# A change to a kernel

A Trainium2 kernel in raw Bass. Each change is traced through the code before it is run; then its result is given, and at the end why.

## The inputs

The reference program's inputs, by name, type and shape:

~~~text
L0_attn_x: float32 [2, 1024, 512]
L0_attn_Wq: float32 [512, 512]
L0_attn_bq: float32 [512]
L0_attn_Wk: float32 [512, 512]
L0_attn_bk: float32 [512]
L0_attn_Wv: float32 [512, 512]
L0_attn_bv: float32 [512]
L0_attn_Wo: float32 [512, 512]
L0_attn_bo: float32 [512]
L0_ffn_gate_w: float32 [1792, 512]
L0_ffn_gate_su: float32 [1792, 4]
L0_ffn_gate_sv: float32 [4, 512]
L0_ffn_up_w: float32 [1792, 512]
L0_ffn_up_su: float32 [1792, 4]
L0_ffn_up_sv: float32 [4, 512]
L0_ffn_down_w: float32 [512, 1792]
L0_ffn_down_su: float32 [512, 4]
L0_ffn_down_sv: float32 [4, 1792]
L1_attn_in_proj_w: float32 [10304, 512]
L1_attn_conv_weight: float32 [6144, 4]
L1_attn_conv_bias: float32 [6144]
L1_attn_dt_bias: float32 [64]
L1_attn_A_log: float32 [64]
L1_attn_D: float32 [64]
L1_attn_norm_weight: float32 [4096]
L1_attn_out_proj_w: float32 [512, 4096]
L1_ffn_w_gate_up: float32 [2752, 512]
L1_ffn_w_down: float32 [512, 1376]
~~~

## The kernel

This version passes the check below. Parts that the changes do not touch are left out, as marked.

~~~python
from contextlib import ExitStack
import concourse.bass as bass
from concourse import mybir
ALU = mybir.AluOpType
ACT = mybir.ActivationFunctionType
AX = mybir.AxisListType
F32 = mybir.dt.float32
F32R = mybir.dt.float32r
BF16 = mybir.dt.bfloat16
B, L, D = 2, 1024, 512
P = 128
TT = L // P
KT = D // P
HALF = 512
EPS = 1e-5
NEG = -1e30
AH, HD = 32, 16
QUAD = 4
NQ = AH // QUAD
VW = HD + 1
# ... lines 21 to 26 left out
GI = HPG * MP
XT = GI // P
CT = XT + 2
UNITS = 2 * MG
CPH = HALF // P
PROJ_AT = [(0, 1), (2,), (3, 4), (5,)]
SPLIT_AT = {1: (0, 1), 2: (2,), 3: (3, 4), 4: (5,)}
W_PER_G = CT + KT + XT
PROJ_PER_B = 2 * CT * MG
START = 1
ATT, PROJ, FFN0, STEPS_DT, MAMBA, FFN1, PHASES = range(7)
POST, PRE = range(2)
def build(nc, x, w_attn, qk_bias, bv, bo, w_ffn0, lr0, lr0_const, w_ffn1,
          w_mamba, w_dt, conv_par, dt_bias, a_log, d_skip, out):
    ctx = ExitStack()
    with ctx:
        def sb(name, shape, dt=F32, stack=ctx):
            return stack.enter_context(nc.sbuf_tensor(name, shape, dt))
        def sem(name):
            return ctx.enter_context(nc.semaphore(name))
        banks = ctx.enter_context(nc.psum_tensor("banks", [P, 8, HALF], F32))
        bank = [banks[:, i, :] for i in range(8)]
        X = sb("X", [P, TT, D])
        Y = sb("Y", [P, TT, D])
# ... lines 51 to 57 left out
        after = sb("after", [P, P])
# ... lines 59 to 68 left out
        with ExitStack() as s:
            xn = sb("xn", [P, 2, D], stack=s)
        with ExitStack() as s:
            V = sb("V", [P, TT, AH, VW], stack=s)
            with ExitStack() as s2:
# ... lines 74 to 77 left out
                wqk_raw = sb("wqk_raw", [P, 2, D], stack=s2)
                wqk_hi = sb("wqk_hi", [P, 2, D], F32R, stack=s2)
                wqk_lo = sb("wqk_lo", [P, 2, D], F32R, stack=s2)
# ... lines 81 to 86 left out
                rsum = sb("rsum", [P, CPH, QUAD], stack=s2)
                with ExitStack() as s3:
                    wv_raw = sb("wv_raw", [P, KT, D], stack=s3)
                    wv_hi = sb("wv_hi", [P, KT, D], F32R, stack=s3)
                    wv_lo = sb("wv_lo", [P, KT, D], F32R, stack=s3)
                    bv_sb = sb("bv_sb", [P, D], stack=s3)
                with ExitStack() as s3:
# ... lines 94 to 100 stand in the diff
            bo_sb = sb("bo_sb", [P, D], stack=s)
        with ExitStack() as s:
            sb("under_xn_2", [P, 2, D], stack=s)
            f_raw = [sb(f"f_raw{i}", [P, 3, D], stack=s) for i in range(2)]
            f_hi = [sb(f"f_hi{i}", [P, 3, D], F32R, stack=s) for i in range(2)]
            f_lo = [sb(f"f_lo{i}", [P, 3, D], F32R, stack=s) for i in range(2)]
            f_lr = [sb(f"f_lr{i}", [RANK, 3 * P], stack=s) for i in range(2)]
            f_lrc = sb("f_lrc", [RANK, 3 * D], stack=s)
# ... lines 109 to 112 left out
        with ExitStack() as s:
# ... lines 114 to 116 left out
            with ExitStack() as s2:
                m_raw = sb("m_raw", [P, 2, D], stack=s2)
                wx_hi = sb("wx_hi", [P, CT, D], F32R, stack=s2)
                wx_lo = sb("wx_lo", [P, CT, D], F32R, stack=s2)
                wg_hi = sb("wg_hi", [P, KT, D], F32R, stack=s2)
                wg_lo = sb("wg_lo", [P, KT, D], F32R, stack=s2)
                wy_hi = sb("wy_hi", [P, XT, D], F32R, stack=s2)
                wy_lo = sb("wy_lo", [P, XT, D], F32R, stack=s2)
                cpar = sb("cpar", [P, CT * (MK + 1) + XT], stack=s2)
# ... lines 126 to 154 left out
                g_th = sb("g_th", [P, GI], stack=s2)
                yv = sb("yv", [P, GI], stack=s2)
                ss = sb("ss", [P, 1], stack=s2)
                rg = sb("rg", [P, 1], stack=s2)
                yn = sb("yn", [P, GI], stack=s2)
                yt_hi = sb("yt_hi", [P, XT, P], F32R, stack=s2)
                yt_lo = sb("yt_lo", [P, XT, P], F32R, stack=s2)
# ... lines 162 to 170 stand in the diff
        wv_in, wv_ready, v_used = sem("wv_in"), sem("wv_ready"), sem("v_used")
        wo_in, wo_ready, at_done, at_hi, at_free, o_done, o_free = (
            sem(n) for n in ("wo_in", "wo_ready", "at_done", "at_hi", "at_free", "o_done", "o_free"))
        wqk_in, wqk_ready, wqk_used = sem("wqk_in"), sem("wqk_ready"), sem("wqk_used")
        ring_done, ring_free = sem("ring_done"), sem("ring_free")
        part_hi_ready, part_lo_ready = sem("part_hi_ready"), sem("part_lo_ready")
        stacked = [sem("stacked0"), sem("stacked1")]
        ones_rows = sem("ones_rows")
        mx_ready, misc_done, misc_free = sem("mx_ready"), sem("misc_done"), sem("misc_free")
        mt_ready, mt_in = sem("mt_ready"), sem("mt_in")
        st_done = [sem("st_done0"), sem("st_done1")]
        exp_done = [sem("exp_done0"), sem("exp_done1")]
        masked = [sem("masked0"), sem("masked1")]
        pv_done, ot_ready, o_zero = sem("pv_done"), sem("ot_ready"), sem("o_zero")
        F = [{n: sem(f"{n}_{i}") for n in (
# ... lines 186 to 188 left out
        dt_w_in, dt_w_ready, dt_mm, dt_sum, dt_soft, dt_a, dt_cs, dt_exp = (
            sem(n) for n in ("dt_w_in", "dt_w_ready", "dt_mm", "dt_sum", "dt_soft", "dt_a", "dt_cs", "dt_exp"))
        m_raw_in = [sem("m_raw_in0"), sem("m_raw_in1")]
        m_hi, m_split, cpar_in = sem("m_hi"), sem("m_split"), sem("cpar_in")
        gt_ready, m_zero = sem("gt_ready"), sem("m_zero")
        proj_done, gate_done = sem("proj_done"), sem("gate_done")
        pre_ready, conv_ready, cth_ready, xbc_ready = (
            sem(n) for n in ("pre_ready", "conv_ready", "cth_ready", "xbc_ready"))
        gate_th, gate_used = sem("gate_th"), sem("gate_used")
        xtr_done, x_tm_ready = sem("xtr_done"), sem("x_tm_ready")
        bc_done, bc_ready = sem("bc_done"), sem("bc_ready")
        au_ready, d_done, decay_ready, m_ready = (sem(n) for n in ("au_ready", "d_done", "decay_ready", "m_ready"))
        pool_x = sem("pool_x")
        inter_done, inter_used, intra_done, y_ready = (
            sem(n) for n in ("inter_done", "inter_used", "intra_done", "y_ready"))
        ss_ready, rg_ready, yn_ready = sem("ss_ready"), sem("rg_ready"), sem("yn_ready")
# ... lines 205 to 211 stand in the diff
        def held(eng, semaphore, value):
            eng.wait_ge(semaphore, value)
            eng.sem_inc(held_waits, 1)
        def leave(eng, b, phase):
            eng.drain().then_inc(phase_end, 1)
        def enter(eng, b, phase):
            held(eng, phase_end, START + b * (5 * PHASES) + 5 * phase)
        STEPS = [(s, j) for s in range(2) for j in range(CPH * (s + 1))]
        PIECES = [(h, i, s, min((i + 1) * P - s * HALF, HALF), s == i // CPH)
                  for h in range(QUAD) for i in range(TT) for s in range(i // CPH + 1)]
        NS, NP = len(STEPS), len(PIECES)
        RING = 4 * (NQ // 2) + TT + NQ * NP
        STACKED = 16 * 6 * QUAD
        AHEAD = 8
# ... lines 226 to 236 stand in the diff
            for _ in range(AHEAD):
                yield "piece", *pieces.pop(0)
            for t in range(NQ):
                for n in range(NS):
                    if n == NS - AHEAD // 4 and t + 1 < NQ:
                        yield "maxima", t + 1
                    for q in range(4):
                        if q < 2:
                            yield "scores", t, n, q
                        elif n > 0:
                            yield "values", t, n - 1, q - 2
                        if pieces:
                            yield "piece", *pieces.pop(0)
                    if n == 1 and t > 0:
                        yield "turn", t - 1, 1
                    if n == 7:
                        yield "turn", t, 0
                    if t % 2 and n < 8 and n % 2 and (t + 3) // 2 < NQ // 2:
                        yield "proj", (t + 3) // 2, n // 2
                for q in range(2):
                    yield "values", t, NS - 1, q
            yield "turn", NQ - 1, 1
        ORDER = list(attention_order())
        def m_uses(last):
            uses = []
            for c in range(TT):
                s = c // CPH
                if not (last and s == 1):
                    uses += [("proj", s * CT + ft) for ft in PROJ_AT[c % CPH]]
                uses.append(("gate", c))
            return uses
        @block.sync
# ... lines 269 to 275 stand in the diff
                        held(sp, wqk_ready, b * 8 + 2 * f)
                        held(sp, part_lo_ready, b * 16 + 4 * f)
                    sp.dma_start(wqk_raw[:], w_attn[KT + 2 * f:KT + 2 * f + 2].rearrange("n p c -> p n c")
                                 ).then_inc(wqk_in, 16)
                    sp.dma_start(qk_b[:], qk_bias[f]).then_inc(wqk_in, 16)
                def stack(t):
                    f, par = t // 2, t % 2
                    held(sp, part_hi_ready, b * 16 + 4 * f + 4)
                    held(sp, part_lo_ready, b * 16 + 4 * f + 4)
                    if t >= 4:
                        held(sp, pv_done, b * (NQ * NS) + (t - 3) * NS)
                    for h in range(QUAD):
                        src = slice(HD * (QUAD * par + h), HD * (QUAD * par + h + 1))
                        for dst, which, parts in ((stack_q[f % 2], 0, (part_hi, part_hi, part_lo)),
                                                  (stack_k[f % 2], 1, (part_hi, part_lo, part_hi))):
                            for r, part in enumerate(parts):
                                at = 64 * par + HD * r
                                sp.dma_start(dst[at:at + HD, h, :].bitcast(F32),
                                             part[src, which, :].bitcast(F32)).then_inc(stacked[par], 16)
                def put_maxima(t):
                    held(sp, mt_ready, b * NQ + t + 1)
                    for r, part in ((0, mt_hi), (1, mt_lo)):
                        at = 64 * (t % 2) + ROWS + r
                        sp.dma_start(stack_q[t // 2 % 2][at:at + 1, :, :].bitcast(F32),
                                     part[:].bitcast(F32)).then_inc(mt_in, 16)
# ... lines 301 to 305 left out
                sp.dma_start(wv_raw[:], w_attn[0:KT].rearrange("n p c -> p n c")).then_inc(wv_in, 16)
# ... lines 307 to 311 left out
                held(sp, v_used, b + 1)
# ... lines 313 to 318 left out
                put_maxima(2)
                load_qk(3)
                stack(4)
                stack(5)
                put_maxima(3)
                put_maxima(4)
                stack(6)
# ... lines 326 to 335 stand in the diff
                    f = F[i]
                    def load(p, par, first):
                        t = p * 2 + par
                        if not first:
                            held(sp, f["w_ready"], (b * n + t) * 3 - 3)
                        sp.dma_start(f_raw[par][:], w[t].rearrange("m p c -> p m c")).then_inc(f[f"raw_in{par}"], 16)
                        if lowrank:
# ... lines 343 to 352 left out
                leave(sp, b, FFN0)
                enter(sp, b, STEPS_DT)
                for dst, src in ((wdt_raw[:], w_dt), (dtb[:], dt_bias), (alog[:], a_log), (dsk[:], d_skip)):
                    sp.dma_start(dst, src).then_inc(dt_w_in, 16)
                leave(sp, b, STEPS_DT)
                def m_load(g, at, use, first=False):
                    if not first:
                        held(sp, m_split, b * (MG * W_PER_G) + use - 1)
# ... lines 361 to 364 left out
                def m_group(g, last):
                    for n in range(CT, W_PER_G):
                        m_load(g, n, g * W_PER_G + n)
                    if not last:
                        for n in range(CT - 1):
                            m_load(g + 1, n, g * W_PER_G + (W_PER_G + n))
                        held(sp, conv_ready, b * PROJ_PER_B + g * (2 * CT) + 2 * CT)
                        held(sp, m_split, b * (MG * W_PER_G) + g * W_PER_G + W_PER_G)
                        sp.dma_start(cpar[:], conv_par[g + 1]).then_inc(cpar_in, 16)
                        m_load(g + 1, CT - 1, g * W_PER_G + (W_PER_G + CT - 1))
                with sp.Fori(0, MG - 1) as g:
                    m_group(g, False)
                m_group(MG - 1, True)
                leave(sp, b, MAMBA)
# ... lines 379 to 387 stand in the diff
            def three(dst, a_hi, a_lo, w_hi, w_lo, kt, first, last):
                pe.matmul(dst, a_hi(kt), w_hi(kt), start=first, stop=False)
                pe.matmul(dst, a_lo(kt), w_hi(kt), start=False, stop=False)
                return pe.matmul(dst, a_hi(kt), w_lo(kt), start=False, stop=last)
            def tokens(dst, i, w_hi, w_lo, cols=None):
                tok = slice(i * P, (i + 1) * P)
                for kt in range(KT):
# ... lines 395 to 397 left out
            def features(dst, w_hi, w_lo, s):
                tok = slice(s * HALF, (s + 1) * HALF)
# ... lines 400 to 413 left out
            def ffn(b, i, n, lowrank):
                f = F[i]
                def factor(p, par, m, first=False):
# ... lines 417 to 420 left out
                    if not (first and m < 2):
                        pe.wait_ge(f["weff"], (b * n + t) * 3 + m - 1)
                    if m < 2:
                        for k in range(KT):
                            r = pe.matmul(dst[:, k * P:(k + 1) * P],
                                          f_lrc[:, m * D + k * P:m * D + (k + 1) * P],
                                          f_lr[par][:, m * P:(m + 1) * P], start=True, stop=True,
                                          skip_group_check=True)
                    else:
                        r = pe.matmul(dst[:], f_lr[par][:, 2 * P:3 * P], f_lrc[:, 2 * D:3 * D],
                                      start=True, stop=True)
                    r.then_inc(f["lr_done"], 1)
                def gate(t, par, s, first=False):
                    if s == 0:
                        pe.wait_ge(f["w_ready"], (b * n + t) * 3 + 1)
                    if not first:
# ... lines 437 to 442 left out
                def down(t, par, i, first=False):
                    if i == 0:
                        pe.wait_ge(f["w_ready"], (b * n + t) * 3 + 3)
                    if i % CPH == 0:
                        pe.wait_ge(f["h_ready"], (b * n + t) * 2 + (i // CPH + 1))
                    for i in (i, i + 1):
                        if not (first and i < 2):
                            pe.wait_ge(f["dn_used"], (b * n + t) * TT + i - 1)
                        tok = slice(i * P, (i + 1) * P)
# ... lines 452 to 454 left out
                def step(p, par, more2, more1, first=False):
                    t = p * 2 + par
                    for q in range(4):
# ... lines 458 to 461 left out
                        down(t, par, 2 * q, first)
# ... lines 463 to 477 left out
            with pe.Fori(0, B) as b:
# ... lines 479 to 483 left out
                for what, *arg in ORDER:
# ... lines 485 to 501 left out
                    elif what == "piece":
# ... lines 503 to 505 left out
                        if n == 0:
                            pe.wait_ge(stacked[t % 2], (b * (NQ // 2) + t // 2 + 1) * STACKED)
# ... lines 508 to 517 left out
                    elif what == "maxima":
                        t, = arg
                        pe.wait_ge(mx_ready, b * NQ + t + 1)
                        pe.wait_ge(misc_free, START + b * (3 * NQ) + misc)
                        pe.transpose(bank[7][0:QUAD * TT, 0:P], mx[:, 0, :], ident[:]).then_inc(misc_done, 1)
                        misc += 1
                    elif what == "scores":
# ... lines 525 to 531 left out
                        if n == 0 and p == 0:
                            pe.wait_ge(mt_in, START + (b * NQ + t + 1) * 32)
                        pe.wait_ge(exp_done[p], START + it)
# ... lines 535 to 541 left out
                    elif what == "values":
# ... lines 543 to 546 left out
                        if j == 0 and p == 0:
                            pe.wait_ge(ot_ready, START + b * (2 * NQ) + 2 * t + s)
                        if j * P >= s * HALF:
                            pe.wait_ge(masked[p], b * (NQ * TT) + (t * TT + j + 1))
                        else:
                            pe.wait_ge(exp_done[p], START + it + 1)
# ... lines 553 to 557 left out
                        if p == 1:
                            r.then_inc(pv_done, 1)
                    elif what == "turn":
                        t, s = arg
                        pe.wait_ge(ot_ready, START + b * (2 * NQ) + 2 * t + s + 1)
                        pe.wait_ge(misc_free, START + b * (3 * NQ) + misc)
# ... lines 564 to 569 left out
                for i in range(TT + 1):
# ... lines 571 to 577 left out
                    if i > 0:
                        if i == 1:
                            pe.wait_ge(wo_ready, b + 1)
# ... lines 581 to 583 left out
                        tokens(bank[(i - 1) % 2][:], i - 1, wo_hi, wo_lo).then_inc(o_done, 1)
# ... lines 585 to 602 left out
                def bank_read(g, at, uses):
                    if at < 2:
                        pe.wait_ge(pre_ready, b * PROJ_PER_B + CT + g * (2 * CT))
                        pe.wait_ge(gate_used, START + (b * MG + g) * TT)
                        return
                    kind, n = uses[at - 2]
                    if kind == "proj":
                        pe.wait_ge(pre_ready, b * PROJ_PER_B + CT + g * (2 * CT) + (n + 1))
                    else:
                        pe.wait_ge(gate_used, START + (b * MG + g) * TT + (n + 1))
                def turn_out(it):
                    pe.wait_ge(yn_ready, START + it + 1)
# ... lines 615 to 617 left out
                def project_out(it):
                    pe.wait_ge(yt_ready, START + it + 1)
# ... lines 620 to 632 left out
                def m_group(g, first, last):
                    uses = m_uses(last)
                    at = 0
                    for c in range(TT):
# ... lines 637 to 641 left out
                        pe.wait_ge(yt_ready, START + (it if start else it - 1))
                        pe.wait_ge(x_tm_ready, START + it)
# ... lines 644 to 654 left out
                        while uses[at][0] == "proj":
# ... lines 656 to 664 left out
                            if not turned:
                                pe.wait_ge(x_tm_ready, START + it + 1)
# ... lines 667 to 670 left out
                        if not turned:
                            pe.wait_ge(x_tm_ready, START + it + 1)
# ... lines 673 to 676 left out
                        tokens(bank[at % 2][:], c, wg_hi, wg_lo).then_inc(gate_done, 1)
# ... lines 678 to 719 left out
        def _(act):
# ... lines 721 to 723 left out
            def normed_y(e):
                for i in range(TT):
                    if i % CPH == 0:
                        act.wait_ge(rstd_ready[POST], e * 2 + i // CPH + 1)
                    act.activation(Y[:, i, :], Y[:, i, :], ACT.Identity, scale=rstd[:, POST, i:i + 1],
                                   bias=shift[:, POST, i:i + 1]).then_inc(y_normed, 1)
            def normed_x(e):
                for i in range(TT + 1):
                    if i < TT:
                        if i % CPH == 0:
                            act.wait_ge(rstd_ready[PRE], e * 2 + i // CPH + 1)
                        if i >= 2:
                            act.wait_ge(xt_done, e * TT + i - 1)
                        act.activation(xn[:, i % 2, :], X[:, i, :], ACT.Identity, scale=rstd[:, PRE, i:i + 1],
                                       bias=shift[:, PRE, i:i + 1]).then_inc(xn_ready, 1)
# ... lines 739 to 759 left out
            with act.Fori(0, B) as b:
# ... lines 761 to 763 left out
                for what, *arg in ORDER:
                    if what == "proj":
                        f, use = arg
                        which, s = use // 2, use % 2
                        if use == 0:
                            act.wait_ge(wqk_in, (b * (NQ // 2) + f + 1) * 32)
                        if use == 0 and f > 0:
                            act.wait_ge(stacked[0], (b * (NQ // 2) + f) * STACKED)
                            act.wait_ge(stacked[1], (b * (NQ // 2) + f) * STACKED)
# ... lines 773 to 776 left out
                    elif what in ("piece", "values_in"):
                        ring += 1
                    elif what == "scores":
# ... lines 780 to 782 left out
                        it = b * (NQ * NS) + (t * NS + n)
                        if p == 0 and (t > 0 or n >= 2):
                            act.wait_ge(pv_done, it - 1)
                        act.wait_ge(st_done[p], it + 1)
                        act.activation(probs[n % 2][:, 2 * p:2 * p + 2, 0:w], banks[:, 2 * p:2 * p + 2, 0:w],
                                       ACT.Exp, scale=1.0 / HD ** 0.5).then_inc(exp_done[p], 1)
                leave(act, b, ATT)
                enter(act, b, PROJ)
# ... lines 791 to 793 left out
                leave(act, b, PROJ)
                normed_y(b * 4 + 0)
                normed_x(b * 4 + 1)
                enter(act, b, FFN0)
                ffn(b, 0, NF0)
                leave(act, b, FFN0)
                normed_y(b * 4 + 1)
                normed_x(b * 4 + 2)
                enter(act, b, STEPS_DT)
                def split_hi(dst, n, g):
                    act.wait_ge(m_raw_in[n % 2], (b * (MG * W_PER_G // 2) + g * (W_PER_G // 2) + n // 2) * 16 + 16)
                    raw = m_raw[:, n % 2, :]
                    if n >= CT + KT:
                        col = CT * (MK + 1) + (n - CT - KT)
                        act.activation(raw, raw, ACT.Copy, scale=cpar[:, col:col + 1])
                        act.drain()
                    act.copy(dst, raw).then_inc(m_hi, 1)
                held(act, cpar_in, (b * MG + 1) * 16)
                for n in range(2):
                    split_hi(wx_hi[:, n, :], n, 0)
# ... lines 814 to 817 left out
                act.drain()
                act.activation(dt_abs[:], dt_abs[:], ACT.Exp, scale=-1.0)
                act.drain()
                act.activation(dt_sp[:], dt_abs[:], ACT.Ln, bias=ones[:, 0:1]).then_inc(dt_soft, 1)
                for n in range(2, CT):
                    split_hi(wx_hi[:, n, :], n, 0)
# ... lines 824 to 827 left out
                leave(act, b, STEPS_DT)
                def before_conv(src, pi, n, s, first=False):
                    ft, par = n % CT, n % 2
                    act.drain()
                    act.wait_ge(proj_done, pi + 1)
                    if not first:
                        act.wait_ge(xbc_ready, pi - 1)
                    act.copy(pre[par][:, 0:MK - 1], carry[:, ft, :] if s else zeros[:, 0:MK - 1])
                    act.copy(pre[par][:, MK - 1:], src)
                    if not s:
                        act.copy(carry[:, ft, :], src[:, HALF - MK + 1:HALF])
                    o = ft * (MK + 1)
                    act.activation(conv[par][:], src, ACT.Identity, scale=cpar[:, o + MK - 1:o + MK],
# ... lines 841 to 847 left out
                    act.copy(yt_hi[:], turned(bank[2])).then_inc(yt_hi_ready, 1)
                def decay_exp(it):
                    act.wait_ge(d_done, START + it + 1)
                    act.wait_ge(intra_done, START + it)
                    act.activation(decay[:].rearrange("p (a h) l -> p a (h l)", a=2), banks[:, 4:6, :], ACT.Exp
                                   ).then_inc(decay_ready, 1)
                def m_group(g, first, last):
# ... lines 855 to 874 stand in the diff
                            if n == CT:
                                held(act, cpar_in, (b * MG + g + 2) * 16)
                            s1 = 1 if n < CT else 0
                            before_conv(bank[at % 2], p0 + n, n, s1)
# ... lines 879 to 884 stand in the diff
                                conv_tanh(p0 + n, n, s1)
                            at += 1
                        if start:
# ... lines 888 to 893 stand in the diff
                        at += 1
                        act.wait_ge(y_ready, START + it + 1)
                        act.activation(bank[7], yv[:], ACT.Square, accum_out=ss[:]).then_inc(ss_ready, 1)
                        if c == 0:
                            act.wait_ge(mo_done, START + it)
                            for k in range(2):
                                split_hi(wy_hi[:, k, :], CT + KT + k, g)
                        if not last:
                            if c == TT - 1:
                                for k in range(2):
                                    split_hi(wg_hi[:, k, :], CT + k, g + 1)
                            for ft in SPLIT_AT.get(c, ()):
                                act.wait_ge(proj_done, b * PROJ_PER_B + g * (2 * CT) + (CT + ft + 1))
                                split_hi(wx_hi[:, ft, :], ft, g + 1)
# ... lines 908 to 913 left out
                for k in range(KT):
                    split_hi(wg_hi[:, k, :], CT + k, 0)
                enter(act, b, MAMBA)
# ... lines 917 to 921 left out
                leave(act, b, MAMBA)
                normed_y(b * 4 + 2)
                normed_x(b * 4 + 3)
                enter(act, b, FFN1)
                ffn(b, 1, NF1)
                leave(act, b, FFN1)
                normed_y(b * 4 + 3)
# ... lines 929 to 935 stand in the diff
                    own = slice(h * CPH, (h + 1) * CPH)
# ... lines 937 to 942 stand in the diff
                        dve.bn_aggr(mv[:, kind, i, :], stats[:, kind, i, :])
                    dve.drain()
                    dve.tensor_scalar(neg_mean[:, kind, own], mv[:, kind, own, 0], -1.0, None, ALU.mult)
                    dve.tensor_scalar(var_eps[:, kind, own], mv[:, kind, own, 1], EPS, None, ALU.add)
                    dve.drain().then_inc(var_ready[kind], 1)
            def norm_lo(e):
# ... lines 949 to 952 left out
            def ffn(b, i, n, lowrank):
# ... lines 954 to 959 left out
                def hidden(t, par, s):
                    it = (b * n + t) * 2 + s
                    dve.drain()
# ... lines 963 to 965 left out
                def hidden_lo(t, par, s):
                    dve.wait_ge(f["hi_done"], (b * n + t) * 2 + s + 1)
                    cols = slice(s * HALF, (s + 1) * HALF)
# ... lines 969 to 988 left out
                for s in range(2):
                    hidden(0, 0, s)
                    dve.drain()
                    hidden_lo(0, 0, s)
                held(dve, f["y_zero"], b + 1)
                with dve.Fori(0, (n - 2) // 2) as p:
                    for par in range(2):
                        step(p, par, True, True)
# ... lines 997 to 1004 stand in the diff
                dve.memset(V[:, :, :, HD:VW], 1.0)
                ring, misc, mx_turned = 0, 0, 0
                for what, *arg in ORDER:
                    if what == "proj":
                        f, use = arg
                        which, cols = use // 2, slice(use % 2 * HALF, (use % 2 + 1) * HALF)
# ... lines 1011 to 1015 left out
                        dve.drain().then_inc(ring_free, 1)
                        ring += 1
                    elif what == "values_in":
# ... lines 1019 to 1025 left out
                        if i == TT - 1:
                            dve.drain().then_inc(v_used, 1)
                        ring += 1
                    elif what == "piece":
                        t, n = arg
                        h, i, s, cols, _ = PIECES[n]
                        if n == 0 and t > 0:
                            dve.wait_ge(misc_done, b * (3 * NQ) + mx_turned)
                        dve.wait_ge(ring_done, b * RING + ring + 1)
                        dve.tensor_reduce(mx[:, s, h * TT + i:h * TT + i + 1], bank[4 + ring % 2][:, 0:cols],
                                          AX.X, ALU.max).then_inc(ring_free, 1)
                        ring += 1
                    elif what == "maxima":
                        t, = arg
                        dve.drain()
                        m0, m1 = (mx[:, q, :].rearrange("p (h i) -> p h i", i=TT)[:, :, CPH:TT] for q in range(2))
# ... lines 1042 to 1044 left out
                        dve.wait_ge(misc_done, b * (3 * NQ) + misc)
                        dve.wait_ge(mt_in, START + (b * NQ + t) * 32)
                        src = bank[7][0:QUAD * TT, 0:P]
                        dve.tensor_scalar(mt_hi[:], src, -1.0, None, ALU.mult)
                        dve.drain()
                        dve.scalar_tensor_tensor(out=mt_lo[:], in0=src, scalar=-1.0, in1=mt_hi[:].bitcast(F32),
                                                 op0=ALU.mult, op1=ALU.subtract
                                                 ).then_inc(mt_ready, 1)
                        dve.drain().then_inc(misc_free, 1)
                    elif what == "values":
                        t, n, p = arg
                        s, j = STEPS[n]
                        if p == 1 and j == CPH * (s + 1) - 1:
                            dve.wait_ge(pv_done, b * (NQ * NS) + (t * NS + n) + 1)
                            dve.tensor_copy(ot[:], bank[6]).then_inc(ot_ready, 1)
                    elif what == "turn":
                        t, s = arg
                        misc += 1
                        dve.wait_ge(misc_done, b * (3 * NQ) + misc)
                        o = bank[7].rearrange("p (k h r) -> p k h r", k=CPH, h=QUAD)
                        dve.reciprocal(rsum[:], o[:, :, :, HD])
                        dve.drain()
                        cols = slice(t * QUAD * HD, (t + 1) * QUAD * HD)
                        dst = Y[:, s * CPH:(s + 1) * CPH, cols].rearrange("p k (h d) -> p k h d", d=HD)
                        dve.tensor_tensor(dst, o[:, :, :, 0:HD],
                                          rsum[:].unsqueeze(3).broadcast_to([P, CPH, QUAD, HD]), ALU.mult
                                          ).then_inc(misc_free, 1)
                leave(dve, b, ATT)
                enter(dve, b, PROJ)
                dve.wait_ge(wo_in, b * 32 + 32)
                for i in range(TT + 1):
                    if i < TT:
                        dve.wait_ge(at_hi, b * TT + i + 1)
                        tok = slice(i * P, (i + 1) * P)
                        dve.tensor_tensor(xlo[:, :, tok], bank[2 + i % 2].rearrange("p (k t) -> p k t", t=P),
                                          xhi[:, :, tok].bitcast(F32), ALU.subtract).then_inc(at_free, 1)
                    if i > 0:
                        dve.wait_ge(o_done, b * TT + i)
                        dve.tensor_tensor(Y[:, i - 1, :], bank[(i - 1) % 2], bo_sb[:], ALU.add).then_inc(o_free, 1)
# ... lines 1084 to 1105 left out
                dve.drain()
                dve.tensor_tensor(a_all[:], dt_sp[:], by_token(neg_a), ALU.mult).then_inc(dt_a, 1)
                dve.tensor_scalar(tab[:, DTH, :, :], dt_sp[:], 0.5, None, ALU.mult)
                dve.drain()
                dve.tensor_copy(a_r[:], a_all[:])
                dve.drain()
# ... lines 1112 to 1118 left out
                def convolve(pi, n):
                    ft, par = n % CT, n % 2
                    dve.wait_ge(pre_ready, pi + 1)
                    for k in range(MK - 1):
# ... lines 1123 to 1126 left out
                        if k < MK - 2:
                            dve.drain()
# ... lines 1129 to 1133 left out
                def masked(it, sm):
# ... lines 1135 to 1138 left out
                    dve.drain()
# ... lines 1140 to 1142 left out
                def turned_lo(it):
                    dve.wait_ge(yt_hi_ready, it + 1)
                    dve.tensor_tensor(yt_lo[:], bank[2].rearrange("p (k t) -> p k t", t=P), yt_hi[:].bitcast(F32),
                                      ALU.subtract).then_inc(yt_ready, 1)
# ... lines 1147 to 1157 left out
                def m_group(g, first, last):
# ... lines 1159 to 1164 left out
                    for c in range(TT):
# ... lines 1166 to 1187 left out
                        dve.scalar_tensor_tensor(out=g_th[:], in0=g_th[:], scalar=1.0, in1=bank[at % 2],
                                                 op0=ALU.add, op1=ALU.mult).then_inc(gate_used, 1)
# ... lines 1190 to 1194 left out
                        dve.drain()
                        dve.wait_ge(intra_done, START + it + 1)
                        dve.tensor_tensor(yv[:], yv[:], bank[7], ALU.add)
                        dve.drain()
# ... lines 1199 to 1211 left out
                        dve.scalar_tensor_tensor(out=yn[:], in0=yv[:], scalar=rg[:], in1=g_th[:],
                                                 op0=ALU.mult, op1=ALU.mult).then_inc(yn_ready, 1)
# ... lines 1214 to 1237 left out
        def _(pool):
# ... lines 1239 to 1243 left out
            pool.drain()
# ... lines 1245 to 1253 left out
            pool.drain()
            pool.tensor_copy(after_r[:], after[:])
            for semaphore in started:
                pool.drain().then_inc(semaphore, START)
            pool.drain().then_inc(consts_ready, 1)
            def split(hi, lo, raw):
                pool.tensor_scalar(hi, raw, 1.0, 1.0, ALU.mult, ALU.mult)
                pool.drain()
                return pool.tensor_tensor(lo, raw, hi.bitcast(F32), ALU.subtract)
            def root(kind, e, h):
                own = slice(h * CPH, (h + 1) * CPH)
                pool.wait_ge(var_ready[kind], e * 2 + h + 1)
                pool.tensor_tensor(rstd[:, kind, own], var_eps[:, kind, own], half_neg[:, 0:CPH], ALU.pow)
                pool.drain()
                pool.tensor_tensor(shift[:, kind, own], neg_mean[:, kind, own], rstd[:, kind, own], ALU.mult
                                   ).then_inc(rstd_ready[kind], 1)
            def add_normed(e, e_next):
                root(POST, e, 0)
                root(POST, e, 1)
                for i in range(TT):
                    pool.wait_ge(y_normed, e * TT + i + 1)
                    pool.tensor_tensor(X[:, i, :], X[:, i, :], Y[:, i, :], ALU.add).then_inc(x_added, 1)
                    if e_next is not None and i == CPH + 1:
                        root(PRE, e_next, 0)
                if e_next is not None:
                    root(PRE, e_next, 1)
                pool.drain()
            def ffn(b, i, n, lowrank):
                f = F[i]
                pool.memset(Y[:], 0.0).then_inc(f["y_zero"], 1)
                def split_tile(p, par, first=False):
                    t = b * n + p * 2 + par
                    for m in range(3):
                        if lowrank:
                            held(pool, f["weff"], t * 3 + (m + 1))
                        elif m == 0:
                            held(pool, f[f"raw_in{par}"], (b * ((n + 1 - par) // 2) + p) * 16 + 16)
                        if not first:
                            if m == 0:
                                held(pool, f["u_done"], t * 2 - 2)
                            if m == 2:
                                held(pool, f["dn_done"], t * TT - TT)
                        split(f_hi[par][:, m, :], f_lo[par][:, m, :], f_raw[par][:, m, :]).then_inc(f["w_ready"], 1)
# ... lines 1297 to 1303 left out
            with pool.Fori(0, B) as b:
                root(PRE, b * 4, 0)
                root(PRE, b * 4, 1)
                enter(pool, b, ATT)
                ring = 0
                for what, *arg in ORDER:
                    if what == "proj":
# ... lines 1311 to 1317 left out
                        held(pool, wqk_in, (b * (NQ // 2) + f + 1) * 32)
                        if f > 0:
                            held(pool, ring_done, b * RING + wqk_last_use)
                        split(wqk_hi[:], wqk_lo[:], wqk_raw[:]).then_inc(wqk_ready, 2)
                    elif what == "values_in":
                        if arg == [0]:
                            held(pool, wv_in, b * 32 + 32)
                            split(wv_hi[:], wv_lo[:], wv_raw[:]).then_inc(wv_ready, 1)
                        ring += 1
                    elif what == "piece":
                        ring += 1
                    elif what == "scores":
                        t, n, p = arg
                        s, j = STEPS[n]
                        if j * P >= s * HALF:
                            held(pool, exp_done[p], START + b * (NQ * NS) + (t * NS + n) + 1)
                            own = probs[n % 2][:, 2 * p:2 * p + 2, 0:P]
# ... lines 1335 to 1344 stand in the diff
                ffn(b, 0, NF0, True)
                leave(pool, b, FFN0)
                add_normed(b * 4 + 1, b * 4 + 2)
                enter(pool, b, STEPS_DT)
                held(pool, dt_w_in, (b + 1) * 64)
                split(wdt_hi[:], wdt_lo[:], wdt_raw[:]).then_inc(dt_w_ready, 1)
                leave(pool, b, STEPS_DT)
# ... lines 1352 to 1355 left out
                def decay_terms(c, it):
                    pool.wait_ge(d_done, START + it)
                    for dst, kind in ((au_hi, AHI), (au_lo, ALO)):
                        r = pool.tensor_tensor(dst[:], upto[:].unsqueeze(1).broadcast_to([P, HPG, P]),
                                               gt[:, kind, c, :].unsqueeze(2).broadcast_to([P, HPG, P]), ALU.mult)
# ... lines 1361 to 1365 left out
                def m_group(g, first, last):
                    sm = (b * MG + g) * (TT - 1)
                    for c in range(TT):
                        it = (b * MG + g) * TT + c
                        pool.wait_ge(x_tm_ready, START + it + 1)
# ... lines 1371 to 1376 left out
                        pool.tensor_tensor(by_head(xd[:]), by_head(x_tm[:]), per_head(gd[:, c // CPH, :]), ALU.mult
                                           ).then_inc(pool_x, 1)
                        if c == 1:
                            for k in range(2, XT):
                                split_lo(wy_hi[:, k, :], wy_lo[:, k, :], CT + KT + k, g)
                        if c == 0 and not first:
                            for k in range(2, KT):
                                split_lo(wg_hi[:, k, :], wg_lo[:, k, :], CT + k, g)
                        if c < TT - 1:
# ... lines 1386 to 1389 left out
                            if c == CPH - 1:
# ... lines 1391 to 1395 left out
                        held(pool, ss_ready, START + it + 1)
                        pool.tensor_scalar(rg[:], ss[:], 4.0 / GI, 4 * EPS, ALU.mult, ALU.add)
                        pool.drain()
                        pool.tensor_tensor(rg[:], rg[:], half_neg[:, 0:1], ALU.pow).then_inc(rg_ready, 1)
                        if c == 0:
                            for k in range(2):
                                split_lo(wy_hi[:, k, :], wy_lo[:, k, :], CT + KT + k, g)
                        if not last:
                            if c == TT - 1:
                                for k in range(2):
                                    split_lo(wg_hi[:, k, :], wg_lo[:, k, :], CT + k, g + 1)
# ... lines 1407 to 1410 left out
                for k in range(KT):
                    split_lo(wg_hi[:, k, :], wg_lo[:, k, :], CT + k, 0)
                enter(pool, b, MAMBA)
                pool.wait_ge(gt_ready, b * (2 * MG) + 1)
                decay_terms(0, b * (MG * TT))
                m_group(0, True, False)
                with pool.Fori(1, MG - 1) as g:
                    m_group(g, False, False)
                m_group(MG - 1, False, True)
                leave(pool, b, MAMBA)
                add_normed(b * 4 + 2, b * 4 + 3)
                enter(pool, b, FFN1)
# ... lines 1423 to 1429 stand in the diff
    from concourse.bass_utils import run_bass_kernel_spmd as run
    a = {k: np.asarray(v) for k, v in inputs.items()}
    def by_out(w):
        n = w.shape[0] // P
        return w.reshape(n, P, KT, P).transpose(0, 3, 2, 1).reshape(n, P, KT * P)
    def by_in(w):
        return w.T.reshape(-1, P, w.shape[0])
# ... lines 1437 to 1441 left out
    qk = np.stack([wq, wk], 1).reshape(2 * KT, P, D)
    arrays = {
        "x": a["L0_attn_x"],
        "w_attn": np.concatenate([by_in(a["L0_attn_Wv"]), qk, by_in(a["L0_attn_Wo"])]),
        "qk_bias": np.stack([a["L0_attn_bq"].reshape(KT, P), a["L0_attn_bk"].reshape(KT, P)], 2),
        "bv": everywhere(a["L0_attn_bv"]),
        "bo": everywhere(a["L0_attn_bo"]),
# ... lines 1449 to 1459 left out
    proj = a["L1_attn_in_proj_w"]
    def channels(v):
        rest = v.shape[1:]
        return np.concatenate([v[:inner].reshape(MG, XT, P, *rest), v[inner:inner + gn].reshape(MG, 1, P, *rest),
                               v[inner + gn:].reshape(MG, 1, P, *rest)], 1)
    xbc_w = channels(proj[inner:2 * inner + 2 * gn])
    arrays["w_mamba"] = np.concatenate([
        by_out(xbc_w.reshape(-1, D)).reshape(MG, CT, P, D),
        proj[:inner].reshape(MG, GI, KT, P).transpose(0, 2, 3, 1),
        a["L1_attn_out_proj_w"].T.reshape(MG, XT, P, D)], 1)
    arrays["w_dt"] = proj[-MH:].T.reshape(KT, P, MH).transpose(1, 0, 2)
    taps = np.concatenate([channels(a["L1_attn_conv_weight"]), channels(a["L1_attn_conv_bias"][:, None])], 3)
    arrays["conv_par"] = np.concatenate([taps.transpose(0, 2, 1, 3).reshape(MG, P, CT * (MK + 1)),
                                         a["L1_attn_norm_weight"].reshape(MG, XT, P).transpose(0, 2, 1)], 2)
# ... lines 1474 to 1478 left out
    for name, v in arrays.items():
        v = np.ascontiguousarray(v)
        feed[f"in_{name}"] = v
        args[name] = nc.dram_tensor(f"in_{name}", v.shape, mybir.dt.from_np(v.dtype), kind="ExternalInput").ap()
    args["out"] = nc.dram_tensor("out_y", (B, L, D), F32, kind="ExternalOutput").ap()
# ... lines 1484 to 1486 left out
~~~

## The check

Each version is built for the chip and then run in the instruction-level simulator with its race detector on. The run must end, and the outputs must be finite and agree with the reference within bounds. A version can fail by a data race, a semaphore race, a deadlock, NaN or inf, wrong values, a read of memory that it has not written, or a refusal by the build. The simulator fills memory that was never written with NaN and refuses most reads of bytes that still belong to an earlier tile. The race detector takes semaphore waits and drains, with what follows from them, as order. Queue order serves between TensorE's matmuls and transposes, except in the row-tile case below; on another engine it does not order a compute instruction's write after an earlier compute instruction's read, whatever the distance. It also counts as data races, when nothing orders them, two engines on one PSUM bank and 32-partition quadrant, reads included; two matmuls from different row tiles of one tiling mode into one bank and quadrant; and two Pool instructions in which different Q7 cores both read or both write the same 16 partitions, the cores being counted from each operand's start partition. A wait on an engine's compute instruction covers its earlier compute instructions. Most reads of SBUF or PSUM bytes last written under another tensor's name are refused, padding included.

## Change 1, to the kernel above

~~~diff
--- before.py
+++ after.py
@@ -94,7 +94,7 @@
                     stack_q.append(sb("stack_q1", [P, QUAD, L], F32R, stack=s3))
                     stack_k.append(sb("stack_k1", [P, QUAD, L], F32R, stack=s3))
         with ExitStack() as s:
-            sb("under_xn_1", [P, 2, D], stack=s)
+            sb("under_values", [P, TT, AH, VW], stack=s)
             wo_raw = sb("wo_raw", [P, KT, D], stack=s)
             wo_hi = sb("wo_hi", [P, KT, D], F32R, stack=s)
             wo_lo = sb("wo_lo", [P, KT, D], F32R, stack=s)
@@ -162,9 +162,8 @@
         consts_ready = sem("consts_ready")
         phase_end = sem("phase_end")
         held_waits = sem("held_waits")
-        x_in = sem("x_in")
-        x_final = sem("x_final")
-        out_done = sem("out_done")
+        x_in = [sem("x_in0"), sem("x_in1")]
+        out_done = [sem("out_done0"), sem("out_done1")]
         var_ready, rstd_ready = [sem("post_var"), sem("pre_var")], [sem("post_rstd"), sem("pre_rstd")]
         y_normed, x_added = sem("y_normed"), sem("x_added")
         xn_ready, xt_done, xt_hi, xt_free = (sem(n) for n in ("xn_ready", "xt_done", "xt_hi", "xt_free"))
@@ -205,7 +204,7 @@
         yt_done, yt_hi_ready, yt_ready, mo_done, mo_used = (
             sem(n) for n in ("yt_done", "yt_hi_ready", "yt_ready", "mo_done", "mo_used"))
         st_mm, state_ready, state_dec = sem("st_mm"), sem("state_ready"), sem("state_dec")
-        started = [phase_end, misc_free, *exp_done, ot_ready, mt_in, gate_used, gate_done, yn_ready, yt_ready, x_tm_ready,
+        started = [*out_done, phase_end, misc_free, *exp_done, ot_ready, mt_in, gate_used, gate_done, yn_ready, yt_ready, x_tm_ready,
                    bc_ready, d_done, decay_ready, pool_x, inter_done, inter_used, intra_done, y_ready, ss_ready,
                    mo_done, mo_used, st_mm]
         block = ctx.enter_context(nc.Block())
@@ -226,11 +225,13 @@
         def attention_order():
             for use in range(4):
                 yield "proj", 0, use
-            for i in range(TT):
+            for i in range(5):
                 yield "values_in", i
             for n in range(NP):
-                if n in (16, 24, 32, 40):
-                    yield "proj", 1, (n - 16) // 8
+                if n in (3, 9, 15):
+                    yield "values_in", 5 + (n - 3) // 6
+                if n in (21, 27, 33, 39):
+                    yield "proj", 1, (n - 21) // 6
                 yield "piece", 0, n
             yield "maxima", 0
             pieces = [(t, n) for t in range(1, NQ) for n in range(NP)]
@@ -269,7 +270,11 @@
         def _(sp):
             sp.wait_ge(consts_ready, 1)
             with sp.Fori(0, B) as b:
-                sp.dma_start(X[:], x[b].rearrange("(t p) d -> p t d", p=P)).then_inc(x_in, 16)
+                for h in range(2):
+                    own = slice(h * CPH, (h + 1) * CPH)
+                    held(sp, out_done[h], START + b * 16)
+                    sp.dma_start(X[:, own, :], x[b].rearrange("(t p) d -> p t d", p=P)[:, own, :]
+                                 ).then_inc(x_in[h], 16)
                 enter(sp, b, ATT)
                 def load_qk(f):
                     if f > 0:
@@ -326,10 +331,10 @@
                 stack(7)
                 for t in range(5, NQ):
                     put_maxima(t)
-                leave(sp, b, ATT)
-                enter(sp, b, PROJ)
+                held(sp, pv_done, b * (NQ * NS) + (NQ - 2) * NS)
                 sp.dma_start(wo_raw[:], w_attn[3 * KT:4 * KT].rearrange("n p c -> p n c")).then_inc(wo_in, 16)
                 sp.dma_start(bo_sb[:], bo).then_inc(wo_in, 16)
+                leave(sp, b, ATT)
                 leave(sp, b, PROJ)
                 enter(sp, b, FFN0)
                 def ffn_loads(i, w, n, lowrank):
@@ -379,9 +384,13 @@
                 enter(sp, b, FFN1)
                 ffn_loads(1, w_ffn1, NF1, False)
                 leave(sp, b, FFN1)
-                held(sp, x_final, b + 1)
-                sp.dma_start(out[b].rearrange("(t p) d -> p t d", p=P), X[:]).then_inc(out_done, 16)
-                held(sp, out_done, b * 16 + 16)
+                for h in range(2):
+                    own = slice(h * CPH, (h + 1) * CPH)
+                    held(sp, x_added, (b * 4 + 3) * TT + (h + 1) * CPH)
+                    sp.dma_start(out[b].rearrange("(t p) d -> p t d", p=P)[:, own, :], X[:, own, :]
+                                 ).then_inc(out_done[h], 16)
+            for h in range(2):
+                sp.wait_ge(out_done[h], START + B * 16)
         @block.tensor
         def _(pe):
             pe.wait_ge(consts_ready, 1)
@@ -855,20 +864,21 @@
                     uses = m_uses(last)
                     at = 0
                     p0 = b * PROJ_PER_B + g * (2 * CT) + CT
+                    def more_splits(c):
+                        if c == 0:
+                            for k in range(2, KT):
+                                split_hi(wg_hi[:, k, :], CT + k, g)
+                        if c == 1:
+                            for k in range(2, XT):
+                                split_hi(wy_hi[:, k, :], CT + KT + k, g)
                     for c in range(TT):
                         it = (b * MG + g) * TT + c
                         start = first and c == 0
                         act.wait_ge(xtr_done, it + 1)
                         act.wait_ge(pool_x, START + it)
                         act.copy(x_tm[:], bank[2]).then_inc(x_tm_ready, 1)
-                        if c == 0 and not first:
-                            for k in range(2, KT):
-                                split_hi(wg_hi[:, k, :], CT + k, g)
                         if not start:
                             decay_exp(it)
-                        if c == 1:
-                            for k in range(2, XT):
-                                split_hi(wy_hi[:, k, :], CT + KT + k, g)
                         turned_yet = start
                         while uses[at][0] == "proj":
                             n = uses[at][1]
@@ -879,6 +889,7 @@
                             if not turned_yet:
                                 turned_hi(it - 1)
                                 turned_yet = True
+                                more_splits(c)
                             if n % CT:
                                 conv_tanh(p0 + (n - 1), n - 1, s1)
                             if n % CT == CT - 1:
@@ -888,6 +899,7 @@
                             decay_exp(it)
                         if not turned_yet:
                             turned_hi(it - 1)
+                            more_splits(c)
                         act.wait_ge(gate_done, START + it + 1)
                         act.wait_ge(yn_ready, START + it)
                         act.activation(g_th[:], bank[at % 2], ACT.Tanh, scale=0.5).then_inc(gate_th, 1)
@@ -929,7 +941,7 @@
         @block.vector
         def _(dve):
             dve.wait_ge(consts_ready, 1)
-            def moments(kind, src, e):
+            def moments(kind, src, e, b=None):
                 dve.drain()
                 for h in range(2):
                     tiles = range(h * CPH, (h + 1) * CPH)
@@ -937,6 +949,8 @@
                     for i in tiles:
                         if kind == PRE and e is not None:
                             dve.wait_ge(x_added, e * TT + i + 1)
+                        if kind == PRE and e is None and i % CPH == 0:
+                            dve.wait_ge(x_in[h], b * 16 + 16)
                         dve.bn_stats(stats[:, kind, i, :], src[:, i, :])
                     dve.drain()
                     for i in tiles:
@@ -997,8 +1011,7 @@
                 for t in range((n - 2) // 2 * 2, n):
                     step(t // 2, t % 2, t + 2 < n, t + 1 < n)
             with dve.Fori(0, B) as b:
-                held(dve, x_in, b * 16 + 16)
-                moments(PRE, X, None)
+                moments(PRE, X, None, b)
                 norm_lo(b * 4)
                 enter(dve, b, ATT)
                 dve.memset(bank[6], 0.0).then_inc(o_zero, 1)
@@ -1335,10 +1348,10 @@
                             pool.affine_select(out=own, in_=own, compare_op=ALU.is_ge, fill=0.0, base=0,
                                                pattern=[[0, 2], [1, P]], channel_multiplier=-1
                                                ).then_inc(masked[p], 1)
+                        if (t, n, p) == (NQ - 1, NS // 2, 0):
+                            held(pool, wo_in, b * 32 + 32)
+                            split(wo_hi[:], wo_lo[:], wo_raw[:]).then_inc(wo_ready, 1)
                 leave(pool, b, ATT)
-                enter(pool, b, PROJ)
-                held(pool, wo_in, b * 32 + 32)
-                split(wo_hi[:], wo_lo[:], wo_raw[:]).then_inc(wo_ready, 1)
                 leave(pool, b, PROJ)
                 add_normed(b * 4 + 0, b * 4 + 1)
                 enter(pool, b, FFN0)
@@ -1423,7 +1436,6 @@
                 ffn(b, 1, NF1, False)
                 leave(pool, b, FFN1)
                 add_normed(b * 4 + 3, None)
-                pool.drain().then_inc(x_final, 1)
 def kernel(**inputs):
     import numpy as np
     import concourse.bacc as bacc
~~~

### Trace

**Step 1. The hunks in order.**
- Pad under `wo_*`: `under_xn_1` (4 KiB) becomes `under_values`, the shape of V.
- `x_in` and `out_done` become pairs; `x_final` goes.
- `started` gains `*out_done`.
- `attention_order`: five `values_in` first, the rest at pieces 3, 9, 15; `proj 1` at 21, 27, 33, 39.
- SP: X loads by halves after `out_done[h]`; the `wo_raw` and `bo_sb` loads move into ATT after a `pv_done` wait; `enter(sp, b, PROJ)` goes; the stores are by halves on `x_added`, with a final wait.
- ACT: `more_splits(c)` after `turned_hi`.
- DVE: `moments` waits `x_in[h]`.
- Pool: the wo split moves to scores (7, 6, 0); `enter(pool, b, PROJ)` and the x_final drain go.

**Step 2. Space and overlay.** V holds 8*32*17*4 = 17408 bytes. The pad has that size and the same stack start, so `wo_raw` begins where V ends, at the start of the s2 buffers. wo_raw, wo_hi, wo_lo and bo_sb span 8+8+8+2 = 26 KiB. Which s2 buffers lie there? Lines 74 to 77 are left out. `stack_q1` and `stack_k1` are appended in s3, so index 0 of each exists outside s3, at 4*1024*4 = 16 KiB apiece. The new wait `(NQ - 2) * NS` = 72 with NQ=8 and NS=12 means that the values of t=0..5 are done. Tiles t=6,7 use f=3, which is index 1. The wait fits an overlay on index 0, but the layout itself is unseen.

**Step 3. The wo loads and split.** SP issues them after `put_maxima(7)` and pv_done 72. Pool waits `wo_in` at b*32+32, both DMAs complete, then writes wo_hi and wo_lo. Could this wait block SP's progress? mt_ready 8 comes from maxima 7, which ORDER places at t=6, n=10. Pool waits at t=7, n=6, so no circle is formed. The tuple (7, 6, 0) does occur in ORDER, outside the mask condition. DVE's own `wo_in` wait covers `bo_sb`. Every byte of wo_raw is DMA-written under its own name.

**Step 4. X by halves.** For b=0, `out_done[h]` >= 1 is met by START, and Pool's increment precedes consts_ready. The store at b=0, h=0 waits x_added >= 3*8+4 = 28; h=1 waits 32. `add_normed` increments once per tile, eight per call and four calls per batch, so 28 means tiles 0 to 3 of the last add. At b=1 the load waits out_done[h] >= 17, after the store of that half. Pool has also finished adding tiles 4 to 7 by then, since SP has passed the x_added wait for 32 before half 0 reloads. ACT's earlier X reads precede its y_normed increments, which Pool waited for. The last wait is 1+32 = 33. There is one DMA in flight per semaphore.

**Step 5. moments.** With e None, i=0 waits x_in[0] and i=4 waits x_in[1], at b*16+16. Does DVE overwrite `var_eps[:, PRE]` too early at b=1? x_in[0] follows x_added 28, which follows Pool's `root(PRE, 3, ...)` in Pool's order. Ordered.

**Step 6. attention_order.** The values_in indices are 0..4, then 5, 6, 7; the projections give uses 0..3 at n=21..39. The ring total is unchanged. The stack buffers of index 1 overlay the wv weights, and SP holds `v_used`, which is raised after i=7. Piece 0 now precedes v_used, so stack(0) must be issued before `held(sp, v_used, b + 1)`. Lines 307 to 311 and 313 to 318 are left out; this stays open.

**Step 7. ACT more_splits.** In the first group at c=0, `start` makes turned_yet True and nothing is called, as the old `not first` did. In a later group at c=0 it is called once, at whichever turned_hi runs; the same holds at c=1. The n order stays wg 2,3, wy 0,1, wy 2,3. Does turned_hi(it-1) need Pool work that stands behind the new splits? yn_ready(it-1) needs rg(it-1), which Pool issued at the end of the previous c, before its split_lo. No cycle is seen.

**Step 8. The phase counter.** `leave` is `eng.drain().then_inc(phase_end, 1)`, and `enter` waits START + b*30 + 5*phase. For b=0, PROJ waits 6, five increments above START. Formerly each of five engines left ATT and none could leave PROJ before passing that wait, so exactly the five ATT increments met it.

Now SP runs `leave(sp, b, ATT)` followed by `leave(sp, b, PROJ)` with nothing between, and Pool does likewise. SP gives 2 and Pool gives 2. ACT's own ATT leave makes 5, so phase_end is 1+5 = 6. `enter(act, b, PROJ)` passes with TensorE and DVE still in ATT. On another schedule the same 6 is met by one leave from each engine.

Is this early path reachable? SP's leaves need only `put_maxima(7)` with its mt_ready wait, pv_done 72 and the DMA issue. Pool's last attention work is the mask of t=7, n=11, which precedes TensorE's last values. TensorE then has turn (7,1) still to issue, and DVE has to evacuate it. So four SP and Pool increments precede the DVE leave in any normal run.

**Step 9. Does anything restore the order?** FFN0 waits 11, ten increments. Only ten leaves can exist by then, so that barrier is sound, and PROJ is the only one broken. At b=1 the threshold is 36 and the same substitution is possible.

Is the data hurt as well? Turn (7,1) on TensorE waits for misc_free of the previous turn, so Y tiles 0 to 3 are final. Tiles 4 to 7 are finished by DVE's last turn. TensorE's waits in lines 571 to 577 are left out, but banks 2 and 3 alternate and DVE raises at_free only after that turn in its own program. A wait on at_free, if one stands there, would order tiles 4 to 7. ACT's and DVE's PROJ work follows at_done and at_hi. A data race is therefore not shown.

The semaphore itself is another matter. No wait separates SP's or Pool's second increment from the three `enter` waits at 6, and those increments are interchangeable with the ATT leave of TensorE, ACT or DVE. A wait that different increments can meet is exactly the named fault.

**Step 10. Weighing.** The halves of X, the split move and the wo overlay trace as ordered where printed. The open points are stack(0) against v_used (a deadlock if SP's hidden order is wrong) and TensorE's reads of Y in PROJ. The fault on the printed lines is `phase_end` at PROJ: two engines count twice towards a five-engine barrier, in both batches and on every schedule. The forecast is a semaphore race at the PROJ entry, with a data race on Y as the second possibility.

Verdict before the run: it fails with a semaphore race (chance of passing: 17 in 100).

### Result

The version failed with a semaphore race.

~~~text
SemaphoreRace: PE (I-4874) increments semaphore 101:phase_end from 6 to 7 and is not ordered after Activation (I-10132)'s wait for it >= 6, which can be met by SP (I-422) (incremented it to 2), SP (I-423) (incremented it to 3), Pool (I-16558) (incremented it to 5), Pool (I-16559) (incremented it to 6) and also by SP (I-422) (incremented it to 2), Pool (I-16558) (incremented it to 5), Pool (I-16559) (incremented it to 6) and this update: on hardware the wait may pass after either.
~~~

## Trying a fix

Step 8 found it. SP (I-422, I-423) and Pool (I-16558, I-16559) are the paired ATT and PROJ leaves; Activation waits for 6 at PROJ; the PE update from 6 to 7 is likely its ATT leave. Both engines need `enter` between their leaves.

~~~diff
--- before.py
+++ after.py
@@ -336,4 +336,5 @@
                 sp.dma_start(bo_sb[:], bo).then_inc(wo_in, 16)
                 leave(sp, b, ATT)
+                enter(sp, b, PROJ)
                 leave(sp, b, PROJ)
                 enter(sp, b, FFN0)
@@ -1353,4 +1354,5 @@
                             split(wo_hi[:], wo_lo[:], wo_raw[:]).then_inc(wo_ready, 1)
                 leave(pool, b, ATT)
+                enter(pool, b, PROJ)
                 leave(pool, b, PROJ)
                 add_normed(b * 4 + 0, b * 4 + 1)
~~~

No PROJ leave can now precede the fifth ATT leave, so 6 and 36 each have one set of increments. The wo loads and split stay inside ATT. Both waits follow those engines' ATT work, so no circle arises, and no space changes. The PE update from 6 to 7 suggests that attention ended, which weakens the `v_used` worry. The hidden overlay under `wo_raw` and the moved Mamba splits remain the main risk. Chance of passing: 84 in 100.

The patched version passed the check.

The run confirms that the two restored waits remove the reported race, and it shows no second fault in the early `wo` load and split; the patched version was not run on a chip. The patch cures the fault. It gives up only the removal of the PROJ wait on SP and Pool. SP goes from there straight to the FFN0 wait; Pool first runs `add_normed(b * 4 + 0, b * 4 + 1)`, whose `root` waits for `var_ready`. That the PE update is its ATT leave remains a guess at left-out lines. No other printed place needs mending.

## Why change 1 failed

The rule comes from the check's message and the counter code: a wait on a count must not be satisfiable by two different sets of increments, when nothing orders the spare one after the wait or after the increments that it counted. In the kernel before the change, the two `enter` calls kept each second leave behind the full set of first leaves.

On a chip the barrier would also open early, since engines are unsynchronized except through semaphores. Whether data suffers depends on further waits in left-out PROJ lines, so harm is unclear and not run.

The trace in hindsight. The forecast was right, and Step 8 decided it. The words "on every schedule" in Step 10 go too far: Step 8 itself names a schedule on which one leave from each engine makes up the 6. It is enough that the order allows the other set. Steps 2, 6 and 9 touched left-out lines: the overlay on index 0, `stack(0)` before `v_used`, and TensorE's waits in PROJ. The patched version keeps the overlay, the new order and the early `wo` split, so the check finds no fault in them there. It reports no race on Y in the patched version, whose barrier is whole; whether the failing one had such a race stays open.

To carry over. When a phase wait is removed from an engine that still increments a shared counting barrier, count how many increments each engine can make before the threshold; a second one from one engine can replace another's first.
